# A change to a kernel

A Trainium2 kernel in raw Bass. Each change is traced through the code before it is run; then its result is given, and at the end why.

## The inputs

From the reference program:

~~~python
kernel_name = 'mk_seq_preln_d1_jaxref_r8_008e20'
~~~

The reference program's inputs, by name, type and shape:

~~~text
L0_attn_x: float32 [32, 256, 128]
L0_attn_W_in: float32 [512, 128]
L0_attn_conv_w: float32 [256, 1, 4]
L0_attn_conv_b: float32 [256]
L0_attn_W_gate: float32 [96, 256]
L0_attn_W_delta: float32 [256, 64]
L0_attn_delta_bias: float32 [256]
L0_attn_A_log: float32 [256, 16]
L0_attn_D: float32 [256]
L0_attn_W_out: float32 [128, 256]
L0_ffn_gate_w: float32 [8, 128]
L0_ffn_w_gate: float32 [8, 128, 176]
L0_ffn_w_up: float32 [8, 128, 176]
L0_ffn_w_down: float32 [8, 176, 128]
L0_ffn_sw_gate: float32 [128, 352]
L0_ffn_sw_up: float32 [128, 352]
L0_ffn_sw_down: float32 [352, 128]
~~~

## The kernel

This version passes the check below. Parts that the changes do not touch are left out, as marked.

~~~python
import math
from contextlib import ExitStack
import concourse.bass as bass
from concourse import mybir
ALU = mybir.AluOpType
ACT = mybir.ActivationFunctionType
AX = mybir.AxisListType
F32 = mybir.dt.float32
F32R = mybir.dt.float32r
P = 128
SEQS, T, DIM = 32, 256, 128
HIDDEN, STATES, RANK, TAPS = 256, 16, 64, 4
HALVES = HIDDEN // P
TILES = T // P
GS = 4
CB = P // GS
JB = P // CB
SG = STATES // GS
GROUPS = HALVES * SG
GATES = RANK + 2 * STATES
EXPERTS, WIDTH, SHARED = 8, 176, 352
ROUTED = EXPERTS * WIDTH
FEATURES = ROUTED + SHARED
RCHUNKS = ROUTED // P
CHUNKS = -(-FEATURES // P)
LAST = FEATURES - (CHUNKS - 1) * P
NSH = CHUNKS - RCHUNKS
PADDED = CHUNKS * P
PAIRS = CHUNKS // 2
COMBS = 1 + (RCHUNKS - 1) // 2
PARTS = 2
# ... lines 32 to 34 left out
LOW = 32
FILL = 6
RX, RU, RI, RS, RR, RP = 5, 3, 4, 3, 3, 3
OWN = (0, 4)
OTHERS = GROUPS - len(OWN)
GATE_BANK = [0, 2, 1, 0, 0, 0, 0]
UP_BANK = [1, 0, 2, 1, 1, 2, 1]
EARLY = 4
COMB_BANK = [0, 1, 0, 1, 0, 1]
# ... lines 44 to 57 left out
def build(nc, x, W_in, conv_w, conv_b, W_gate, W_delta, delta_bias, A_log, Dskip, W_out,
          gate_w, w_gate, w_up, w_down, sw_gate, sw_up, sw_down, out):
    with ExitStack() as ctx:
        def sb(name, shape, dt=F32):
            return ctx.enter_context(nc.sbuf_tensor(name, shape, dt))
        def sem(name):
            return ctx.enter_context(nc.semaphore(name))
        features = sb("features", [P, CHUNKS, T])
        state = sb("state", [P, RS, JB, T])
        read = sb("read", [P, RR, JB, T])
        read_own = sb("read_own", [P, JB, T])
        rep = [sb(f"rep{i}", [P, JB, 2, T]) for i in range(RP)]
        scratch = features[:].rearrange("p c t -> p (c t)")
        wconv_rows = scratch[:, 0:1024].rearrange("p (c k d) -> p c k d", c=HALVES, k=TAPS)
        win_rows = scratch[:, 1024:1536].rearrange("p (c d) -> p c d", d=DIM)
        wgate_rows = scratch[0:GATES, 1536:1792]
        wout_rows = scratch[:, 1792:2048]
        wdelta_rows = scratch[:, 2048:2176].rearrange("p (c r) -> p c r", c=HALVES)
        router_rows = scratch[0:EXPERTS, 2176:2304]
# ... lines 77 to 84 stand in the diff
        neg_a = sb("neg_a", [P, HALVES * JB * SG])
        skip = sb("skip", [P, HALVES, P])
        eps = sb("eps", [P, 1])
        wconv = [sb(f"wconv{i}", [DIM, HALVES, TAPS, P], F32R) for i in range(PARTS)]
        wo = [sb(f"wo{i}", [DIM, HALVES, P], F32R) for i in range(PARTS)]
        wg = sb("wg", [P, HALVES, GATES])
        wdelta = sb("wdelta", [GATES + 1, HALVES, P])
        wout = sb("wout", [P, HALVES, DIM])
        router = sb("router", [DIM, EXPERTS])
        router_parts = [sb(f"router_part{i}", [DIM, EXPERTS], F32R) for i in range(PARTS)]
        ffn_gate = [sb(f"ffn_gate{i}", [DIM, PADDED], F32R) for i in range(PARTS)]
        ffn_up = [sb(f"ffn_up{i}", [DIM, PADDED], F32R) for i in range(PARTS)]
        ffn_down = sb("ffn_down", [P, CHUNKS, DIM])
        ident = sb("ident", [P, P])
        neg_identr = sb("neg_identr", [P, P], F32R)
        sum_sel = sb("sum_sel", [P, CB])
        csel = sb("csel", [LOW + EXPERTS, ROUTED], F32R)
# ... lines 102 to 114 left out
        z_sb = sb("z_sb", [P, HALVES, T])
        dd = sb("dd", [P, HALVES, 2, T])
# ... lines 117 to 134 left out
        decay_ps = ctx.enter_context(nc.psum_tensor("decay_ps", [P, 2, JB, T], F32))
        banks = [ctx.enter_context(nc.psum_tensor(f"work{i}_ps", [P, 512], F32)) for i in range(3)]
# ... lines 137 to 139 left out
        proj_ps = banks[0][:, 0:TILES * DIM]
        delta_ps = banks[1][:].rearrange("p (c t) -> p c t", c=HALVES)
        combT_ps = banks[1][0:LOW + EXPERTS, 0:T]
        gate_ps = banks[2]
        xnT_ps = banks[2][:, 0:T]
        conv_ps = banks[2]
        g_ps = banks[2][0:GATES, 0:T]
        z_ps = banks[2][:].rearrange("p (c t) -> p c t", c=HALVES)
        xn2T_ps = banks[2][:, 0:T]
        logit_ps = banks[2][:, 0:16].rearrange("p (j e) -> p j e", j=TILES)
        marked_ps = banks[1][:, 0:TILES * (FILL + EXPERTS)].rearrange("p (j e) -> p j e", j=TILES)
# ... lines 151 to 156 stand in the diff
        ffn_loaded = sem("ffn_loaded")
        padded = sem("padded")
        ffn_high = sem("ffn_high")
        ffn_ready = sem("ffn_ready")
# ... lines 161 to 166 stand in the diff
        stats_done = sem("stats_done")
        ln1_var = sem("ln1_var")
        ln2_var = sem("ln2_var")
# ... lines 170 to 187 left out
        z_mm = sem("z_mm")
        z_copied = sem("z_copied")
        delta_done = sem("delta_done")
        du_done = sem("du_done")
        dd_done = sem("dd_done")
# ... lines 193 to 221 left out
        hc_done = sem("hc_done")
        down_mm = sem("down_mm")
        result_done = sem("result_done")
# ... lines 225 to 233 stand in the diff
            (router_rows, gate_w),
            (vector_rows[0:HALVES, :], conv_b.rearrange("(c p) -> c p", p=P)),
            (wdelta[GATES:GATES + 1, :, :], delta_bias.rearrange("(o c p) -> o c p", o=1, p=P)),
            (vector_rows[HALVES:, :], Dskip.rearrange("(c p) -> c p", p=P)),
        ]
        for g in range(SG):
            setup_loads.append((a_log_rows[g * HALVES * JB:(g + 1) * HALVES * JB, :].rearrange("b (c s) -> b c s", s=GS),
                                A_log.rearrange("(b c) (g s) -> g b c s", c=CB, s=GS)[g]))
        ffn_loads = [
            (gate_staged[:, NSH * P:].rearrange("d (e f) -> d e f", e=EXPERTS), w_gate.rearrange("e d f -> d e f")),
            (gate_staged[:, 0:SHARED], sw_gate),
            (up_staged[:, NSH * P:].rearrange("d (e f) -> d e f", e=EXPERTS), w_up.rearrange("e d f -> d e f")),
            (up_staged[:, 0:SHARED], sw_up),
            (ffn_down[:, NSH:, :], w_down.rearrange("e f d -> (e f) d").rearrange("(c p) d -> p c d", p=P)),
            (ffn_down[:, 0:NSH - 1, :], sw_down[0:SHARED - LAST, :].rearrange("(c p) d -> p c d", p=P)),
            (ffn_down[0:LAST, NSH - 1, :], sw_down[SHARED - LAST:, :]),
# ... lines 250 to 267 stand in the diff
                if on(1):
                    n = k + 1
                    sp.wait_ge(bc_out, 16 * (n + 1))
                    sp.wait_ge(inject_done, count(GROUPS * k))
                    sp.wait_ge(read_done, count(OTHERS * k))
                    sp.wait_ge(read_own_done, count(len(OWN) * k))
                    for which, landed in enumerate((b_in, c_in)):
                        rows_of = bc_dram[:, which, :, :].rearrange("s g t -> s (g t)")
                        sp.dma_start(bc[n % 2][:, which, :, :].rearrange("p g t -> p (g t)"),
                                     rows_of.unsqueeze(0).broadcast_to([CB, GS, SG * T])).then_inc(landed, 16)
                if on(-3):
                    n = k - 3
                    sp.wait_ge(result_done, n + 1)
                    sp.dma_start(out_t[n], result[n % 2][:]).then_inc(stored[n % 2], 16)
                if on(4):
                    n = k + 4
                    sp.wait_ge(x1_done, count(n - RX + 1))
                    sp.dma_start(x_in[n % RX][:], x_t[n]).then_inc(x_loaded[n % RX], 16)
                if on(1):
# ... lines 287 to 292 stand in the diff
                        for j in range(JB):
# ... lines 294 to 306 stand in the diff
        def _(pool):
            pool.memset(ident[:], 0.0).then_inc(ident_steps, 1)
            pool.memset(sum_sel[:], 1.0).then_inc(ident_steps, 1)
            pool.memset(csel_rows, 0.0).then_inc(ident_steps, 1)
            pool.wait_ge(ident_steps, 3)
            pool.affine_select(out=ident[:], in_=ident[:], compare_op=ALU.not_equal, fill=1.0, base=0,
                               pattern=[[-1, P]], channel_multiplier=1).then_inc(consts, 1)
            pool.affine_select(out=sum_sel[:], in_=sum_sel[:], compare_op=ALU.is_ge, fill=0.0, base=0,
                               pattern=[[-GS, CB]], channel_multiplier=1).then_inc(ident_steps, 1)
            pool.wait_ge(ident_steps, 4)
# ... lines 317 to 334 stand in the diff
                    at = GROUPS * n + q
                    if g == 0:
                        pool.wait_ge(rep_in[half], 16 * JB * (n + 1))
# ... lines 338 to 341 left out
                    b_all = bc[n % 2][:, 0, g, :].unsqueeze(1).broadcast_to([P, JB, T])
                    pool.tensor_tensor(inject[:, at % RI], du_all, b_all, ALU.mult).then_inc(inject_done, 1)
                def read_group(n, q):
                    half, g = divmod(q, SG)
# ... lines 346 to 350 left out
                    c_all = bc[n % 2][:, 1, g, :].unsqueeze(1).broadcast_to([P, JB, T])
                    pool.tensor_tensor(read[:, at % RR], state[:, at % RS], c_all, ALU.mult).then_inc(read_done, 1)
# ... lines 353 to 370 left out
                if on(3) or on(-1):
                    pool.wait_ge(ln_rstd, k + 4)
                    pool.tensor_tensor(shift[:], neg_mean[:], rstd[:], ALU.mult).then_inc(ln_shift, 1)
                if on(1):
                    inject_group(k + 1, 0)
# ... lines 376 to 397 stand in the diff
                    at = PAIRS * f + p
                    act.wait_ge(ffg_mm, at + 1)
                    act.wait_ge(h_done, count(at - 1))
                    act.activation(g_silu[p % 2][:], banks[GATE_BANK[p]][:], ACT.Silu).then_inc(silu_done, 1)
                def decays(n, q):
                    half, g = divmod(q, SG)
                    at = GROUPS * n + q
                    if g == 0:
                        act.wait_ge(rep_in[half], 16 * JB * (n + 1))
                    if (q - 2) % GROUPS in OWN:
                        act.wait_ge(decay_zero, owned_before(at - 1) + 1)
                    else:
                        act.wait_ge(state_done, count(at - 1))
                    for j in range(JB):
                        col = (g * HALVES + half) * JB + j
                        last = act.activation(decay_ps[:, at % 2, j, 1:T], rep[(HALVES * n + half) % RP][:, j, 0, 1:T], ACT.Exp,
                                              scale=neg_a[:, col:col + 1])
                    last.then_inc(decay_done, 1)
# ... lines 416 to 420 left out
                if on(2):
# ... lines 422 to 424 left out
                    for j in range(TILES):
                        last = act.activation(xn[:, j, :], x_in[n % RX][:, j, :], ACT.Identity, scale=rstd[:, j:j + 1],
                                              bias=shift[:, j:j + 1])
                    last.then_inc(ln1_done, 1)
# ... lines 429 to 431 left out
                if on(1):
                    n = k + 1
                    act.wait_ge(gate_mm, n + 1)
# ... lines 435 to 441 stand in the diff
                    act.activation(expd[:], shifted[:, :, FILL:], ACT.Exp).then_inc(expd_done, 1)
                    act.wait_ge(comb_steps, 4 * f)
                    act.activation(scores[:, :, 1, :], shifted[:, :, FILL:], ACT.Exp, bias=small[:, 0:1]).then_inc(expd_done, 1)
                if on(0):
                    decays(k, 2)
                if on(2):
                    n = k + 2
                    act.wait_ge(xnT_mm, n + 1)
                    act.wait_ge(gate_mm, n)
# ... lines 451 to 457 stand in the diff
                    act.copy(ffn_up[0][:], up_staged).then_inc(ffn_high, 1)
                if on(-2):
                    act.wait_ge(combT_mm, f + 1)
                    act.wait_ge(cb_mm, COMBS * f)
                    act.copy(combT[:], combT_ps).then_inc(combT_done, 1)
                if on(2):
# ... lines 464 to 472 stand in the diff
                    act.wait_ge(du_done, n)
                    if on(-2):
                        act.wait_ge(combT_done, f + 1)
                    act.activation(delta_ps, z_sb[:], ACT.Softplus).then_inc(delta_done, 1)
                if on(2) or on(-2):
# ... lines 478 to 484 stand in the diff
                        act.wait_ge(rep_in[half], 16 * JB * n)
                    act.copy(dd[:, :, 0, :], delta_ps).then_inc(dd_done, 1)
# ... lines 487 to 492 stand in the diff
                                              bias=conv_bias[:, half:half + 1])
                    last.then_inc(u_done, 1)
                if on(-2):
                    silu(5)
                if on(2):
                    n = k + 2
                    act.wait_ge(g_mm, n + 1)
# ... lines 500 to 505 stand in the diff
                    act.preload_act_table_set("natural_log_exp_and_others")
                if on(0):
                    decays(k, 5)
                if on(3) or on(-1):
# ... lines 510 to 517 left out
                    act.activation(rstd[:], log_var[:], ACT.Exp, scale=-0.5).then_inc(ln_rstd, 1)
                if on(0):
                    decays(k, 6)
                if on(-1):
                    n = k - 1
                    act.wait_ge(ln_shift, k + 4)
                    act.wait_ge(xn2T_mm, n)
                    for j in range(TILES):
                        last = act.activation(xn2[:, j, :], x1[n % 2][:, j, :], ACT.Identity,
# ... lines 527 to 533 stand in the diff
                    act.copy(z_sb[:], z_ps).then_inc(z_copied, 1)
                if on(0):
                    decays(k, 7)
                if on(-1):
                    n = k - 1
                    act.wait_ge(xn2T_mm, n + 1)
                    act.wait_ge(ffu_mm, count(PAIRS * (n - 1)))
# ... lines 541 to 550 stand in the diff
                dve.memset(part[:, 0:TAPS - 1].bitcast(F32), 0.0).then_inc(prep, 1)
            dve.memset(comb_parts[:].bitcast(F32), 0.0).then_inc(prep, 1)
            dve.memset(mean_var[:], 1.0).then_inc(prep, 1)
            dve.memset(eps[:], EPS).then_inc(prep, 1)
            dve.memset(shifted[:], 2.0).then_inc(prep, 1)
# ... lines 556 to 593 stand in the diff
                    at = GROUPS * k + q
                    dve.wait_ge(decay_done, at + 1)
                    dve.wait_ge(inject_done, at + 1)
                    decays = decay_ps[:, at % 2].rearrange("p j t -> p (j t)")
                    if q in OWN:
                        to = decays
                    else:
                        dve.wait_ge(read_done, count(others(k, q) - RS + 1))
                        to = state[:, others(k, q) % RS].rearrange("p j t -> p (j t)")
                    dve.tensor_tensor_scan(to, decays,
                                           inject[:, at % RI].rearrange("p j t -> p (j t)"), 0.0,
                                           ALU.mult, ALU.add).then_inc(state_done, 1)
                def read_own_group(q):
# ... lines 607 to 612 left out
                    dve.tensor_tensor(read_own[:], decay_ps[:, q % 2], c_all, ALU.mult).then_inc(read_own_done, 1)
                    dve.wait_ge(read_own_done, at + 1)
                    dve.memset(decay_ps[:, q % 2, :, 0:1], 0.0).then_inc(decay_zero, 1)
# ... lines 616 to 622 left out
                def weigh(i):
                    chunks = comb_chunks(i)
                    to = features[:, chunks[0]:chunks[-1] + 1, :].rearrange("p c t -> p (c t)")
# ... lines 626 to 649 left out
                if on(-2):
# ... lines 651 to 666 left out
                    dve.scalar_tensor_tensor(out=comb_ps, in0=picked, scalar=SCALE,
                                             in1=inv_ps.unsqueeze(2).broadcast_to([P, TILES, EXPERTS]), op0=ALU.mult,
                                             op1=ALU.mult).then_inc(comb_steps, 1)
                    dve.wait_ge(comb_steps, 4 * f + 4)
                    dve.wait_ge(combT_mm, f)
                    dve.tensor_copy(comb_parts[:, :, 0:EXPERTS], comb_ps).then_inc(comb_split, 1)
# ... lines 673 to 678 left out
                if on(-2):
                    dve.wait_ge(comb_split, 2 * f + 1)
                    dve.tensor_tensor(comb_parts[:, :, LOW:], comb_ps, comb_parts[:, :, 0:EXPERTS].bitcast(F32),
                                      ALU.subtract).then_inc(comb_split, 1)
# ... lines 683 to 685 left out
                if on(-1):
                    n = k - 1
                    dve.wait_ge(proj_mm, n + 1)
                    dve.wait_ge(result_done, count(k - 2))
                    dve.tensor_tensor(x1[n % 2][:].rearrange("p j d -> p (j d)"), proj_ps,
# ... lines 691 to 703 stand in the diff
                    dve.tensor_tensor(ffn_up[1][:], up_staged, ffn_up[0][:].bitcast(F32),
                                      ALU.subtract).then_inc(ffn_ready, 1)
                if on(0):
                    take_y(k, 0)
                if on(3):
# ... lines 709 to 711 left out
                    for j in range(TILES):
                        last = dve.bn_stats(stats1[:, j, :], x_in[n % RX][:, j, :])
                    last.then_inc(stats_done, 1)
# ... lines 715 to 719 left out
                if on(-1):
# ... lines 721 to 723 left out
                    for j in range(TILES):
                        last = dve.bn_stats(stats2[:, j, :], x1[n % 2][:, j, :])
                    last.then_inc(stats_done, 1)
# ... lines 727 to 730 left out
                if on(-1):
                    n = k - 1
                    dve.wait_ge(stats_done, min(k + 4, SEQS) + n + 1)
# ... lines 734 to 749 left out
                if on(-1):
# ... lines 751 to 754 left out
                    dve.tensor_tensor(shifted[:, :, FILL:], logit_ps, top[:].unsqueeze(2).broadcast_to([P, TILES, EXPERTS]),
                                      ALU.subtract).then_inc(shifted_done, 1)
                if on(-2):
                    weigh(5)
                if on(-1):
                    n = k - 1
# ... lines 761 to 786 stand in the diff
                    half, g = divmod(q, SG)
                    at = GROUPS * n + q
                    if g == 0:
                        pe.matmul(y_ps, skip[:, half, :], u[n % RU][:, half, :], start=True, stop=False,
# ... lines 791 to 794 left out
                    else:
                        pe.wait_ge(read_done, others(n, q) + 1)
                        products = read[:, others(n, q) % RR]
                    for j in range(JB):
                        last = pe.matmul(y_ps[j * CB:(j + 1) * CB, :], sum_sel[:], products[:, j, :],
                                         start=False, stop=(g == SG - 1), skip_group_check=True)
                    last.then_inc(sum_done, 1)
                def gates(p, n):
                    for side in range(2):
                        chunk = 2 * p + side
                        for w, d in PRODUCTS:
                            last = pe.matmul(banks[GATE_BANK[p]][:, side * T:(side + 1) * T],
                                             ffn_gate[w][:, chunk * P:(chunk + 1) * P], xn2T_parts[n % 2][d][:],
                                             start=(w + d == 0), stop=(d == 1))
                    last.then_inc(ffg_mm, 1)
                def ups(p, n):
                    for side in range(2):
                        chunk = 2 * p + side
                        for w, d in PRODUCTS:
                            last = pe.matmul(banks[UP_BANK[p]][:, side * T:(side + 1) * T],
# ... lines 815 to 819 left out
                def spread_comb(i):
                    pe.wait_ge(combT_done, f + 1)
                    for at, chunk in enumerate(comb_chunks(i)):
                        last = pe.matmul(banks[COMB_BANK[i]][:, at * T:(at + 1) * T], csel[:, (chunk - NSH) * P:(chunk - NSH + 1) * P],
                                         combT[:], start=True, stop=True)
                    last.then_inc(cb_mm, 1)
                def down(chunk, n):
# ... lines 827 to 829 left out
                    else:
                        pe.wait_ge(hc_done, COMBS * n + (chunk - NSH + 1) // 2 + 1)
                    fresh = chunk == 0 and not on(0)
                    for j in range(TILES):
                        last = pe.matmul(down_ps[:, j * DIM:(j + 1) * DIM], features[0:r, chunk, j * P:(j + 1) * P],
                                         ffn_down[0:r, chunk, :], start=fresh and j == 0, stop=(chunk == CHUNKS - 1),
                                         skip_group_check=True)
                    last.then_inc(down_mm, 1)
# ... lines 838 to 850 left out
                    gates(3, f)
                if on(1):
                    n = k + 1
# ... lines 854 to 859 stand in the diff
                            last = pe.matmul(gate_ps[:, half * T:(half + 1) * T], wo[w][:, half, :],
                                             xnT_parts[d][:, TAPS - 1:], start=(w + d == 0), stop=(d == 1))
                    last.then_inc(gate_mm, 1)
# ... lines 863 to 865 left out
                if on(-3):
                    pe.wait_ge(y_taken, HALVES * min(k, SEQS))
                    for chunk in (11, 12, 13):
                        down(chunk, f - 1)
                if on(-1):
# ... lines 871 to 876 left out
                    for j in range(TILES):
                        for half in range(HALVES):
                            last = pe.matmul(proj_ps[:, j * DIM:(j + 1) * DIM], y_gated[:, half, j * P:(j + 1) * P],
                                             wout[:, half, :], start=(half == 0), stop=(half == HALVES - 1))
                    last.then_inc(proj_mm, 1)
                if on(2):
# ... lines 883 to 886 left out
                    for j in range(TILES):
                        last = pe.matmul(xnT_ps[:, j * P:(j + 1) * P], xn[:, j, :], ident[:], start=(j == 0), stop=False,
                                         skip_group_check=True)
                    last.then_inc(xnT_mm, 1)
                if on(-2):
                    pe.wait_ge(comb_split, 2 * f + 2)
                    for j in range(TILES):
                        last = pe.transpose(combT_ps[:, j * P:(j + 1) * P], comb_parts[:, j, :].bitcast(F32), ident[:])
                    last.then_inc(combT_mm, 1)
                if on(0):
                    pe.wait_ge(result_done, count(k - 2))
                    pe.wait_ge(y_taken, HALVES * k)
# ... lines 899 to 911 stand in the diff
                            for tap in range(TAPS):
                                last = pe.matmul(conv_ps[:, half * T:(half + 1) * T], wconv[w][:, half, tap, :],
                                                 xnT_parts[d][:, tap:tap + T], start=(w + d + tap == 0),
                                                 stop=(d == 1 and tap == TAPS - 1))
                    last.then_inc(conv_mm, 1)
# ... lines 917 to 926 left out
                if on(-2):
                    pe.wait_ge(silu_done, pair(4))
                    gates(5, f)
                    if on(1):
                        pe.wait_ge(dd_done, k + 2)
                        pe.wait_ge(du_done, k + 2)
                    else:
                        pe.wait_ge(combT_done, f + 1)
# ... lines 935 to 940 stand in the diff
                                         stop=(half == HALVES - 1))
                    last.then_inc(g_mm, 1)
# ... lines 943 to 957 left out
                if on(-2):
# ... lines 959 to 962 left out
                    if not on(0):
                        pe.wait_ge(y_taken, HALVES * SEQS)
# ... lines 965 to 972 left out
                if on(2):
# ... lines 974 to 977 left out
                    for half in range(HALVES):
                        last = pe.matmul(z_ps[:, half, :], wdelta[:, half, :], g_sb[:], start=True, stop=True)
# ... lines 980 to 1008 left out
                if on(-1):
                    n = k - 1
                    pe.wait_ge(xn2T_low, n + 1)
                    for j in range(TILES):
                        for w, d in PRODUCTS:
                            last = pe.matmul(logit_ps[:, j, :], xn2T_parts[n % 2][d][:, j * P:(j + 1) * P],
                                             router_parts[w][:], start=(w + d == 0), stop=(d == 1))
                    last.then_inc(logit_mm, 1)
# ... lines 1017 to 1024 left out
                if on(-1):
                    n = k - 1
                    pe.wait_ge(xn2T_low, n + 1)
                    if k == 1:
                        pe.wait_ge(ffn_ready, PARTS)
                        pe.wait_ge(ffn_loaded, 16 * len(ffn_loads))
# ... lines 1031 to 1036 left out
                    if k == 1:
                        pe.wait_ge(ffn_ready, PARTS)
                        pe.wait_ge(ffn_loaded, 16 * len(ffn_loads))
                    if on(-2):
                        pe.wait_ge(hc_done, COMBS * (f + 1))
                    else:
# ... lines 1043 to 1049 stand in the diff
def kernel(**inputs):
    import numpy as _np
    import concourse.bacc as _bacc
# ... lines 1053 to 1060 left out
    args.append(nc.dram_tensor("out_0_dram", (SEQS, T, DIM), _mybir.dt.float32, kind="ExternalOutput").ap())
# ... lines 1062 to 1064 left out
~~~

## The check

Each version is built for the chip and then run in the instruction-level simulator with its race detector on. The run must end, and the outputs must be finite and agree with the reference within bounds. A version can fail by a data race, a semaphore race, a deadlock, NaN or inf, wrong values, a read of memory that it has not written, or a refusal by the build. The simulator fills memory that was never written with NaN and refuses most reads of bytes that still belong to an earlier tile.

## Change 1, to the kernel above

~~~diff
--- before.py
+++ after.py
@@ -77,8 +77,8 @@
         vector_rows = scratch[0:2 * HALVES, 2304:2432]
         a_log_rows = scratch[0:HALVES * JB * SG, 2432:2560]
         csel_rows = rep[0][:].rearrange("p b w t -> p (b w t)")[0:LOW + EXPERTS, 0:ROUTED]
-        gate_staged = state[:].rearrange("p b j t -> p (b j t)")[:, 0:PADDED]
-        up_staged = read[:].rearrange("p b j t -> p (b j t)")[:, 0:PADDED]
+        gate_staged = scratch[:, 0:PADDED]
+        up_staged = scratch[:, PADDED:2 * PADDED]
         taps = sb("taps", [P, HALVES, TAPS])
         conv_bias = sb("conv_bias", [P, HALVES])
         skip_d = sb("skip_d", [P, HALVES])
@@ -151,6 +151,7 @@
         inv_ps = banks[1][:, 36:38]
         comb_ps = banks[1][:, 48:64].rearrange("p (j e) -> p j e", j=TILES)
         bc_dram = nc.dram_tensor("bc_rows", (GS, 2, SG, T), F32).ap()
+        conv_loaded = sem("conv_loaded")
         w_loaded = sem("w_loaded")
         ident_steps = sem("ident_steps")
         consts = sem("consts")
@@ -161,6 +162,9 @@
         prep = sem("prep")
         prep_a = sem("prep_a")
         turned = sem("turned")
+        neg_ready = sem("neg_ready")
+        conv_ready = sem("conv_ready")
+        act_weights = sem("act_weights")
         weights_ready = sem("weights_ready")
         decay_zero = sem("decay_zero")
         x_loaded = [sem(f"x_loaded{i}") for i in range(RX)]
@@ -225,9 +229,11 @@
         stored = [sem(f"stored{i}") for i in range(2)]
         x_t = x.rearrange("n (j p) d -> n p j d", p=P)
         out_t = out.rearrange("n (j p) d -> n p j d", p=P)
-        setup_loads = [
+        conv_loads = [
             (win_rows, W_in.rearrange("(c p) d -> p c d", p=P)),
             (taps[:], conv_w.rearrange("(c p) o k -> p c (o k)", p=P)),
+        ]
+        setup_loads = [
             (wgate_rows, W_gate),
             (wdelta_rows, W_delta.rearrange("(c p) r -> p c r", p=P)),
             (wout_rows, W_out),
@@ -250,18 +256,23 @@
         ]
         def count(value):
             return max(value, 0)
-        def steps(body):
-            for k in range(-3, SEQS + 3):
-                body(k, lambda lag, k=k: 0 <= k + lag < SEQS)
+        def step(body, k):
+            body(k, lambda lag: 0 <= k + lag < SEQS)
+        def steps(body, first):
+            for k in range(first, SEQS + 3):
+                step(body, k)
         turned_ps = decay_ps[:].rearrange("p w (g h) t -> p (w g) (h t)", h=2)
         turned_vectors = banks[0][:, 16:16 + 2 * HALVES]
         turned_a = banks[0][:, 32:32 + HALVES * JB * SG]
-        HIGH_STEPS = 4 * HALVES + 7 + HALVES
-        WEIGHT_STEPS = HIGH_STEPS + 3 * HALVES + 1
+        ACT_WEIGHTS = 4 * HALVES
+        EARLY_WEIGHTS = 4
+        WEIGHTS = EARLY_WEIGHTS + 1 + HALVES + 1 + HALVES + 1
         block = ctx.enter_context(nc.Block())
         @block.sync
         def _(sp):
             sp.dma_start(x_in[0][:], x_t[0]).then_inc(x_loaded[0], 16)
+            for to, source in conv_loads:
+                sp.dma_start(to, source).then_inc(conv_loaded, 16)
             for to, source in setup_loads:
                 sp.dma_start(to, source).then_inc(w_loaded, 16)
             def body(k, on):
@@ -287,6 +298,8 @@
                     n = k + 1
                     sp.wait_ge(dd_done, n + 1)
                     sp.wait_ge(du_done, n + 1)
+                    if n == 0:
+                        sp.wait_ge(weights_ready, WEIGHTS)
                     for half in range(HALVES):
                         sp.wait_ge(decay_done, count(SG * (HALVES * n + half - RP + 1)))
                         sp.wait_ge(inject_done, count(SG * (HALVES * n + half - RP + 1)))
@@ -294,13 +307,17 @@
                             source = dd[j * CB:(j + 1) * CB, half, :, :].rearrange("c w t -> c (w t)")
                             sp.dma_start(rep[(HALVES * n + half) % RP][:, j, :, :].rearrange("p w t -> p (w t)"),
                                          source.unsqueeze(1).broadcast_to([CB, GS, 2 * T])).then_inc(rep_in[half], 16)
+                if k == -1:
+                    sp.wait_ge(turned, 2)
+                    for to, source in ffn_loads:
+                        sp.dma_start(to, source).then_inc(ffn_loaded, 16)
                 if on(2):
                     n = k + 2
                     sp.wait_ge(g_done, n + 1)
                     sp.wait_ge(b_in, 16 * n)
                     sp.wait_ge(c_in, 16 * n)
                     sp.dma_start(bc_dram.rearrange("s w g t -> (w g) s t"), g_sb[RANK:GATES, :]).then_inc(bc_out, 16)
-            steps(body)
+            steps(body, -3)
             for b in range(2):
                 sp.wait_ge(stored[b], 16 * (SEQS // 2))
         @block.gpsimd
@@ -317,18 +334,6 @@
             pool.affine_select(out=sum_sel[:], in_=sum_sel[:], compare_op=ALU.is_ge, fill=0.0, base=GS - 1,
                                pattern=[[GS, CB]], channel_multiplier=-1).then_inc(consts, 1)
             pool.wait_ge(consts, 2)
-            for part, first in enumerate((0, LOW)):
-                expert_rows = csel_rows[first:first + EXPERTS, :]
-                pool.memset(expert_rows, 1.0).then_inc(ident_steps, 1)
-                pool.wait_ge(ident_steps, 5 + 2 * part)
-                pool.affine_select(out=expert_rows, in_=expert_rows, compare_op=ALU.is_ge, fill=0.0, base=0,
-                                   pattern=[[1, ROUTED]], channel_multiplier=-WIDTH).then_inc(ident_steps, 1)
-                pool.wait_ge(ident_steps, 6 + 2 * part)
-                pool.affine_select(out=expert_rows, in_=expert_rows, compare_op=ALU.is_ge, fill=0.0, base=WIDTH - 1,
-                                   pattern=[[-1, ROUTED]], channel_multiplier=WIDTH).then_inc(consts, 1)
-                pool.wait_ge(consts, 3 + part)
-            for staged in (gate_staged, up_staged):
-                pool.memset(staged[:, SHARED:NSH * P], 0.0).then_inc(padded, 1)
             def body(k, on):
                 def inject_group(n, q):
                     half, g = divmod(q, SG)
@@ -376,22 +381,34 @@
                 reads(5)
                 reads(6)
                 reads(7)
-            steps(body)
+            step(body, -3)
+            for part, first in enumerate((0, LOW)):
+                expert_rows = csel_rows[first:first + EXPERTS, :]
+                pool.memset(expert_rows, 1.0).then_inc(ident_steps, 1)
+                pool.wait_ge(ident_steps, 5 + 2 * part)
+                pool.affine_select(out=expert_rows, in_=expert_rows, compare_op=ALU.is_ge, fill=0.0, base=0,
+                                   pattern=[[1, ROUTED]], channel_multiplier=-WIDTH).then_inc(ident_steps, 1)
+                pool.wait_ge(ident_steps, 6 + 2 * part)
+                pool.affine_select(out=expert_rows, in_=expert_rows, compare_op=ALU.is_ge, fill=0.0, base=WIDTH - 1,
+                                   pattern=[[-1, ROUTED]], channel_multiplier=WIDTH).then_inc(consts, 1)
+                pool.wait_ge(consts, 3 + part)
+            pool.wait_ge(turned, 2)
+            for staged in (gate_staged, up_staged):
+                pool.memset(staged[:, SHARED:NSH * P], 0.0).then_inc(padded, 1)
+            steps(body, -2)
         @block.scalar
         def _(act):
-            act.wait_ge(w_loaded, 16 * len(setup_loads))
-            for to, source in ffn_loads:
-                act.dma_start(to, source).then_inc(ffn_loaded, 16)
-            act.wait_ge(turned, 1)
-            act.activation(neg_a[:], turned_a, ACT.Exp).then_inc(prep_a, 1)
-            for half in range(HALVES):
-                cols = slice(half * P, (half + 1) * P)
-                act.copy(wo[0][:, half, :], turned_ps[:, 2, cols]).then_inc(weights_ready, 1)
-                act.copy(wout[:, half, :], turned_ps[:, 2, (2 + half) * P:(3 + half) * P]).then_inc(weights_ready, 1)
-                act.copy(wg[:, half, :], turned_ps[:, 3, half * P:half * P + GATES]).then_inc(weights_ready, 1)
-                act.copy(wdelta[0:RANK, half, :],
-                         turned_ps[0:RANK, 3, (2 + half) * P:(3 + half) * P]).then_inc(weights_ready, 1)
-            act.wait_ge(weights_ready, WEIGHT_STEPS)
+            def copy_weights():
+                act.wait_ge(turned, 2)
+                for half in range(HALVES):
+                    cols = slice(half * P, (half + 1) * P)
+                    act.copy(wg[:, half, :], turned_ps[:, 3, half * P:half * P + GATES]).then_inc(act_weights, 1)
+                    act.copy(wdelta[0:RANK, half, :],
+                             turned_ps[0:RANK, 3, (2 + half) * P:(3 + half) * P]).then_inc(act_weights, 1)
+                    act.copy(wo[0][:, half, :], turned_ps[:, 2, cols]).then_inc(act_weights, 1)
+                    act.copy(wout[:, half, :], turned_ps[:, 2, (2 + half) * P:(3 + half) * P]).then_inc(act_weights, 1)
+                act.wait_ge(weights_ready, EARLY_WEIGHTS)
+                act.activation(neg_a[:], turned_a, ACT.Exp).then_inc(prep_a, 1)
             def body(k, on):
                 f = k - 2
                 def silu(p):
@@ -435,7 +452,7 @@
                     act.wait_ge(y_taken, count(HALVES * (n - 1)))
                     act.activation(gate[n % 2][:].rearrange("p c t -> p (c t)"), gate_ps[:],
                                    ACT.Silu).then_inc(gate_done, 1)
-                if on(2) or on(0) or on(-2):
+                if k >= -1 and (on(2) or on(0) or on(-2)):
                     act.preload_act_table_set("natural_log_exp_and_others")
                 if on(-2):
                     act.wait_ge(shifted_done, f + 1)
@@ -451,7 +468,7 @@
                     act.copy(xnT_parts[0][:, TAPS - 1:], xnT_ps).then_inc(xnT_high, 1)
                 if on(0):
                     decays(k, 3)
-                if on(1) and not on(0):
+                if k == 1:
                     act.wait_ge(ffn_loaded, 16 * len(ffn_loads))
                     act.wait_ge(padded, 2)
                     act.copy(ffn_gate[0][:], gate_staged).then_inc(ffn_high, 1)
@@ -464,9 +481,15 @@
                     n = k + 2
                     act.wait_ge(xnT_rest, n + 1)
                     act.copy(xnT_parts[1][:, TAPS - 1:], xnT_ps).then_inc(xnT_low, 1)
+                if k == -2:
+                    copy_weights()
+                if k == -1:
+                    act.wait_ge(weights_ready, WEIGHTS)
+                    decays(0, 0)
+                    decays(0, 1)
                 if on(0):
                     decays(k, 4)
-                if on(1):
+                if on(1) and k >= 0:
                     act.preload_act_table_set("softplus")
                     n = k + 1
                     act.wait_ge(z_copied, n + 1)
@@ -478,7 +501,7 @@
                     act.preload_act_table_set("silu_and_others")
                 if on(-2):
                     silu(EARLY)
-                if on(1):
+                if on(1) and k >= 0:
                     n = k + 1
                     act.wait_ge(du_done, n + 1)
                     for half in range(HALVES):
@@ -487,6 +510,8 @@
                 if on(2):
                     n = k + 2
                     act.wait_ge(conv_mm, n + 1)
+                    if k == -2:
+                        act.wait_ge(weights_ready, EARLY_WEIGHTS)
                     act.wait_ge(sum_done, count(GROUPS * (n - RU) + SG + 1))
                     for half in range(HALVES):
                         last = act.activation(u[n % RU][:, half, :], conv_ps[:, half * T:(half + 1) * T], ACT.Silu,
@@ -500,6 +525,13 @@
                     act.wait_ge(bc_out, 16 * n)
                     act.wait_ge(z_mm, n)
                     act.copy(g_sb[0:GATES, :], g_ps).then_inc(g_done, 1)
+                if k == -2:
+                    act.preload_act_table_set("softplus")
+                    act.wait_ge(z_mm, 1)
+                    act.activation(delta_ps, z_ps, ACT.Softplus).then_inc(delta_done, 1)
+                    act.copy(z_sb[:], z_ps).then_inc(z_copied, 1)
+                    act.wait_ge(du_done, 1)
+                    act.copy(dd[:, :, 0, :], delta_ps).then_inc(dd_done, 1)
                 if on(-2):
                     silu(6)
                 if on(3) or on(2) or on(-1):
@@ -527,7 +559,7 @@
                                               scale=rstd[:, TILES + j:TILES + j + 1],
                                               bias=shift[:, TILES + j:TILES + j + 1])
                     last.then_inc(ln2_done, 1)
-                if on(2):
+                if on(2) and k >= -1:
                     n = k + 2
                     act.wait_ge(delta_done, n)
                     act.wait_ge(z_mm, n + 1)
@@ -541,10 +573,11 @@
                     act.copy(xn2T_parts[n % 2][0][:], xn2T_ps).then_inc(xn2T_high, 1)
                     act.wait_ge(xn2T_rest, n + 1)
                     act.copy(xn2T_parts[n % 2][1][:], xn2T_ps).then_inc(xn2T_low, 1)
-                if on(1):
+                if on(1) and k >= 0:
                     decays(k + 1, 0)
                     decays(k + 1, 1)
-            steps(body)
+            step(body, -3)
+            steps(body, -2)
         @block.vector
         def _(dve):
             for part in xnT_parts:
@@ -556,38 +589,6 @@
             dve.memset(small[:], math.log(1e-20)).then_inc(prep, 1)
             dve.memset(wdelta[RANK:GATES, :, :], 0.0).then_inc(prep, 1)
             dve.memset(g_sb[GATES:GATES + 1, :], 1.0).then_inc(prep, 1)
-            dve.wait_ge(w_loaded, 16 * len(setup_loads))
-            for half in range(HALVES):
-                for tap in range(TAPS):
-                    dve.tensor_scalar(wconv_rows[:, half, tap, :], win_rows[:, half, :],
-                                      taps[:, half, tap:tap + 1], None, ALU.mult).then_inc(prep, 1)
-            dve.wait_ge(consts, 4)
-            dve.tensor_copy(csel[:], csel_rows).then_inc(weights_ready, 1)
-            dve.tensor_scalar(neg_identr[:], ident[:], -1.0, None, ALU.mult).then_inc(weights_ready, 1)
-            dve.wait_ge(turned, 1)
-            for half in range(HALVES):
-                dve.tensor_copy(wconv[0][:, half, :, :].rearrange("d k h -> d (k h)"),
-                                turned_ps[:, half, :]).then_inc(weights_ready, 1)
-            dve.wait_ge(prep_a, 1)
-            dve.tensor_copy(router[:], banks[0][:, 0:EXPERTS]).then_inc(weights_ready, 1)
-            dve.tensor_copy(router_parts[0][:], banks[0][:, 0:EXPERTS]).then_inc(weights_ready, 1)
-            dve.tensor_copy(conv_bias[:], turned_vectors[:, 0:HALVES]).then_inc(weights_ready, 1)
-            dve.tensor_copy(skip_d[:], turned_vectors[:, HALVES:]).then_inc(weights_ready, 1)
-            dve.tensor_scalar(neg_a[:], neg_a[:], -1.0, None, ALU.mult).then_inc(weights_ready, 1)
-            dve.wait_ge(weights_ready, HIGH_STEPS)
-            dve.tensor_tensor(router_parts[1][:], router[:], router_parts[0][:].bitcast(F32),
-                              ALU.subtract).then_inc(weights_ready, 1)
-            for half in range(HALVES):
-                dve.tensor_scalar(skip[:, half, :], ident[:], skip_d[:, half:half + 1], None,
-                                  ALU.mult).then_inc(weights_ready, 1)
-            for half in range(HALVES):
-                dve.tensor_tensor(wconv[1][:, half, :, :].rearrange("d k h -> d (k h)"), turned_ps[:, half, :],
-                                  wconv[0][:, half, :, :].rearrange("d k h -> d (k h)").bitcast(F32),
-                                  ALU.subtract).then_inc(weights_ready, 1)
-                dve.tensor_tensor(wo[1][:, half, :], turned_ps[:, 2, half * P:(half + 1) * P],
-                                  wo[0][:, half, :].bitcast(F32), ALU.subtract).then_inc(weights_ready, 1)
-            dve.wait_ge(weights_ready, WEIGHT_STEPS)
-            dve.memset(decay_ps[:, :, :, 0:1], 0.0).then_inc(decay_zero, 1)
             def body(k, on):
                 f = k - 2
                 def scan(q):
@@ -691,13 +692,16 @@
                                       x_in[n % RX][:].rearrange("p j d -> p (j d)"), ALU.add).then_inc(x1_done, 1)
                 if on(0):
                     scan(4)
-                if on(1):
+                if k == -2:
+                    dve.wait_ge(delta_done, 1)
+                    dve.tensor_tensor(dd[:, :, 1, :], delta_ps, u[0][:], ALU.mult).then_inc(du_done, 1)
+                if on(1) and k >= 0:
                     n = k + 1
                     dve.wait_ge(delta_done, n + 1)
                     for half in range(HALVES):
                         dve.wait_ge(rep_in[half], 16 * JB * n)
                     dve.tensor_tensor(dd[:, :, 1, :], delta_ps, u[n % RU][:], ALU.mult).then_inc(du_done, 1)
-                if on(1) and not on(0):
+                if k == 1:
                     dve.wait_ge(ffn_high, PARTS)
                     dve.tensor_tensor(ffn_gate[1][:], gate_staged, ffn_gate[0][:].bitcast(F32),
                                       ALU.subtract).then_inc(ffn_ready, 1)
@@ -761,26 +765,68 @@
                     dve.wait_ge(shifted_done, n + 1)
                     for j in range(TILES):
                         dve.max(out=best[:, j, :], in_=shifted[:, j, :]).then_inc(best_done, 1)
-            steps(body)
+            step(body, -3)
+            dve.wait_ge(conv_loaded, 16 * len(conv_loads))
+            for half in range(HALVES):
+                for tap in range(TAPS):
+                    dve.tensor_scalar(wconv_rows[:, half, tap, :], win_rows[:, half, :],
+                                      taps[:, half, tap:tap + 1], None, ALU.mult).then_inc(prep, 1)
+            dve.wait_ge(consts, 1)
+            dve.tensor_scalar(neg_identr[:], ident[:], -1.0, None, ALU.mult).then_inc(neg_ready, 1)
+            dve.wait_ge(turned, 1)
+            for half in range(HALVES):
+                dve.tensor_copy(wconv[0][:, half, :, :].rearrange("d k h -> d (k h)"),
+                                turned_ps[:, half, :]).then_inc(conv_ready, 1)
+            dve.wait_ge(conv_ready, HALVES)
+            for half in range(HALVES):
+                dve.tensor_tensor(wconv[1][:, half, :, :].rearrange("d k h -> d (k h)"), turned_ps[:, half, :],
+                                  wconv[0][:, half, :, :].rearrange("d k h -> d (k h)").bitcast(F32),
+                                  ALU.subtract).then_inc(conv_ready, 1)
+            dve.wait_ge(turned, 2)
+            dve.tensor_copy(conv_bias[:], turned_vectors[:, 0:HALVES]).then_inc(weights_ready, 1)
+            dve.tensor_copy(skip_d[:], turned_vectors[:, HALVES:]).then_inc(weights_ready, 1)
+            dve.tensor_copy(router[:], banks[0][:, 0:EXPERTS]).then_inc(weights_ready, 1)
+            dve.tensor_copy(router_parts[0][:], banks[0][:, 0:EXPERTS]).then_inc(weights_ready, 1)
+            dve.wait_ge(weights_ready, EARLY_WEIGHTS)
+            dve.tensor_tensor(router_parts[1][:], router[:], router_parts[0][:].bitcast(F32),
+                              ALU.subtract).then_inc(weights_ready, 1)
+            for half in range(HALVES):
+                dve.tensor_scalar(skip[:, half, :], ident[:], skip_d[:, half:half + 1], None,
+                                  ALU.mult).then_inc(weights_ready, 1)
+            dve.wait_ge(prep_a, 1)
+            dve.tensor_scalar(neg_a[:], neg_a[:], -1.0, None, ALU.mult).then_inc(weights_ready, 1)
+            dve.wait_ge(act_weights, ACT_WEIGHTS)
+            for half in range(HALVES):
+                dve.tensor_tensor(wo[1][:, half, :], turned_ps[:, 2, half * P:(half + 1) * P],
+                                  wo[0][:, half, :].bitcast(F32), ALU.subtract).then_inc(weights_ready, 1)
+            dve.wait_ge(weights_ready, WEIGHTS - 1)
+            dve.memset(decay_ps[:, :, :, 0:1], 0.0).then_inc(decay_zero, 1)
+            dve.wait_ge(consts, 4)
+            dve.tensor_copy(csel[:], csel_rows).then_inc(weights_ready, 1)
+            steps(body, -2)
         @block.tensor
         def _(pe):
-            pe.wait_ge(w_loaded, 16 * len(setup_loads))
-            pe.wait_ge(consts, 4)
-            pe.wait_ge(prep, PARTS + 7 + HALVES * TAPS)
-            for half in range(HALVES):
-                cols = slice(half * P, (half + 1) * P)
-                for tap in range(TAPS):
-                    pe.transpose(turned_ps[:, half, tap * P:(tap + 1) * P], wconv_rows[:, half, tap, :], ident[:])
-                pe.transpose(turned_ps[:, 2, cols], win_rows[:, HALVES + half, :], ident[:])
-                pe.transpose(turned_ps[:, 2, (2 + half) * P:(3 + half) * P], wout_rows[:, cols], ident[:])
-                pe.transpose(turned_ps[:, 3, half * P:half * P + GATES], wgate_rows[:, cols],
-                             ident[0:GATES, 0:GATES])
-                pe.transpose(turned_ps[0:RANK, 3, (2 + half) * P:(3 + half) * P], wdelta_rows[:, half, :], ident[:])
-            pe.transpose(banks[0][:, 0:EXPERTS], router_rows, ident[0:EXPERTS, 0:EXPERTS])
-            pe.transpose(turned_vectors, vector_rows, ident[0:2 * HALVES, 0:2 * HALVES])
-            arows = HALVES * JB * SG
-            pe.transpose(turned_a, a_log_rows, ident[0:arows, 0:arows]).then_inc(turned, 1)
-            pe.wait_ge(weights_ready, WEIGHT_STEPS)
+            def turn_conv():
+                pe.wait_ge(consts, 1)
+                pe.wait_ge(prep, PARTS + 7 + HALVES * TAPS)
+                for half in range(HALVES):
+                    for tap in range(TAPS):
+                        last = pe.transpose(turned_ps[:, half, tap * P:(tap + 1) * P], wconv_rows[:, half, tap, :], ident[:])
+                last.then_inc(turned, 1)
+            def turn_rest():
+                pe.wait_ge(w_loaded, 16 * len(setup_loads))
+                pe.transpose(banks[0][:, 0:EXPERTS], router_rows, ident[0:EXPERTS, 0:EXPERTS])
+                pe.transpose(turned_vectors, vector_rows, ident[0:2 * HALVES, 0:2 * HALVES])
+                arows = HALVES * JB * SG
+                pe.transpose(turned_a, a_log_rows, ident[0:arows, 0:arows])
+                for half in range(HALVES):
+                    cols = slice(half * P, (half + 1) * P)
+                    pe.transpose(turned_ps[:, 3, half * P:half * P + GATES], wgate_rows[:, cols],
+                                 ident[0:GATES, 0:GATES])
+                    pe.transpose(turned_ps[0:RANK, 3, (2 + half) * P:(3 + half) * P], wdelta_rows[:, half, :], ident[:])
+                    pe.transpose(turned_ps[:, 2, cols], win_rows[:, HALVES + half, :], ident[:])
+                    last = pe.transpose(turned_ps[:, 2, (2 + half) * P:(3 + half) * P], wout_rows[:, cols], ident[:])
+                last.then_inc(turned, 1)
             def body(k, on):
                 f = k - 2
                 def sum_states(n, q):
@@ -854,6 +900,8 @@
                     if on(-2):
                         pe.wait_ge(h_done, pair(2))
                     else:
+                        if k == -1:
+                            pe.wait_ge(weights_ready, WEIGHTS)
                         pe.wait_ge(z_copied, n + 1)
                     for half in range(HALVES):
                         for w, d in PRODUCTS:
@@ -899,13 +947,19 @@
                     sum_states(k, 0)
                 if on(2):
                     n = k + 2
+                    if k == -2:
+                        pe.wait_ge(neg_ready, 1)
                     pe.wait_ge(xnT_high, n + 1)
                     pe.matmul(xnT_ps, neg_identr[:], xnT_parts[0][:, TAPS - 1:], start=False, stop=True,
                               skip_group_check=True).then_inc(xnT_rest, 1)
+                if k == -2:
+                    turn_rest()
                 if on(0):
                     sum_states(k, 1)
                 if on(2):
                     n = k + 2
+                    if k == -2:
+                        pe.wait_ge(conv_ready, PARTS * HALVES)
                     pe.wait_ge(xnT_low, n + 1)
                     for half in range(HALVES):
                         for w, d in PRODUCTS:
@@ -935,6 +989,8 @@
                     ups(4, f)
                 if on(2):
                     n = k + 2
+                    if k == -2:
+                        pe.wait_ge(act_weights, ACT_WEIGHTS)
                     pe.wait_ge(u_done, n + 1)
                     for half in range(HALVES):
                         last = pe.matmul(g_ps, wg[:, half, :], u[n % RU][:, half, :], start=(half == 0),
@@ -1043,7 +1099,8 @@
                         pe.wait_ge(dd_done, k + 2)
                         pe.wait_ge(du_done, k + 2)
                     ups(0, n)
-            steps(body)
+            turn_conv()
+            steps(body, -2)
 _INS = ['L0_attn_x', 'L0_attn_W_in', 'L0_attn_conv_w', 'L0_attn_conv_b', 'L0_attn_W_gate', 'L0_attn_W_delta',
         'L0_attn_delta_bias', 'L0_attn_A_log', 'L0_attn_D', 'L0_attn_W_out', 'L0_ffn_gate_w', 'L0_ffn_w_gate',
         'L0_ffn_w_up', 'L0_ffn_w_down', 'L0_ffn_sw_gate', 'L0_ffn_sw_up', 'L0_ffn_sw_down']
~~~

### Trace

1. The diff, in order.
   - `gate_staged`/`up_staged` move from `state`/`read` to `scratch` columns 0:1792 and 1792:3584.
   - New semaphores: `conv_loaded`, `neg_ready`, `conv_ready`, `act_weights`.
   - `setup_loads` is split in two. `step`/`steps(body, first)` replace `steps(body)`. New constants appear.
   - SP gets a `weights_ready` wait before the n=0 rep DMAs, and issues `ffn_loads` at k=-1.
   - Pool runs step -3 before building `csel_rows`. The pad memsets wait `turned` 2.
   - ACT runs `copy_weights` at k=-2, the first softplus, z copy and dd copy at k=-2, decays(0,0) and (0,1) at k=-1, and the FFN copies at k=1.
   - DVE runs its weight code after step -3, `du` for n=0 at k=-2, and the FFN subtracts at k=1.
   - PE runs `turn_conv`, skips step -3, and runs `turn_rest` inside k=-2, with new waits at k=-2 and k=-1.

2. Staging space. `features` has 14*256 = 3584 columns and 2*PADDED = 3584, so both views fit exactly. They overlap the setup rows (0:2560). Could a load overwrite rows still being read? PE reads all rows but `win_rows[:, 0:HALVES]` in `turn_conv` and `turn_rest`. DVE's reads and writes of `win_rows`/`wconv_rows` carry `prep` increments that PE waits for at 2+7+8 = 17. SP and Pool wait `turned` 2, behind all of it. Pads cover 352:384, loads cover 0:352 and 384:1792, so they are disjoint. Closed.

3. Could `features` be written as h while staging is still read? ACT copies both at k=1 after `ffn_loaded` 16*7 and `padded` 2. DVE waits `ffn_high` 2 and raises `ffn_ready`. PE waits `ffn_ready` 2 under `if k == 1` before the first gate and up matmuls, and an h product needs those. The write therefore follows the reads.

4. `csel_rows` lives in `rep[0]`. The rep DMA for n=0, half 0 overwrites it. SP first waits `weights_ready` 11. DVE's increments: conv_bias, skip_d, router, router_parts[0] = 4; router_parts[1] = 5; skip = 7; neg_a = 8; wo[1] = 10; csel = 11. The csel copy is last, after `consts` 4. WEIGHTS = 4+1+2+1+2+1 = 11. All increments come from DVE, so no other engine can fill the count. `wait_ge(weights_ready, WEIGHTS - 1)` means 10, met before csel.

5. PSUM banks in setup. `turned_ps[:, i]` is one 2 KiB bank of `decay_ps`. After `turned` 1, DVE reads banks 0 and 1 while `turn_rest` writes 2, 3 and work0. No bank is shared. After `turned` 2, ACT reads 3 and 2 while DVE reads work0. ACT reads `turned_a` in work0 only after `weights_ready` 4, when DVE's four reads there are done; DVE's next operations use SBUF until `prep_a`. DVE reads bank 2 for wo[1] after `act_weights` 8. The column-0 memset over all four banks follows count 10. The Trainium skill's PSUM page asks for ordering by bank and quadrant, reads included; these waits give it. PE's conv and g go to work2, where ACT's xnT reads ended at `xnT_low`.

6. Does a cycle exist at start? DVE step -3 needs only x. ACT step -3 needs DVE's variance. Pool step -3 needs `ln_rstd` 1. PE waits `consts` 1 (Pool, before step -3) and `prep` 17 (DVE after step -3), then `turned` 1. ACT k=-2 makes xn, PE makes xnT, ACT raises `xnT_high`, and PE needs `neg_ready`, which DVE raises before waiting on `turned`. Next `xnT_rest`, then `turn_rest`. ACT enters `copy_weights`, which needs `turned` 2 and `weights_ready` 4. DVE reaches 4 without ACT, then takes `prep_a` and `act_weights`. PE's conv needs `conv_ready` 4, reached before DVE waits for `turned` 2. No cycle.

7. Rest of k=-2. u waits `conv_mm` 1 and has conv_bias. g waits `act_weights` 8 and `u_done`. z uses wdelta rows 0:64 (ACT), 64:96 (memset under `prep`) and 96 (DMA under `w_loaded`), all waited by PE. ACT writes `delta_ps` (work1) from `z_ps` (work2), then copies z. DVE reads work1 after `delta_done` 1. ACT reads work1 for dd only after `du_done` 1. DVE's k=-2 statistics for n=1 come after du, and ACT needs them only after dd. Order holds.

8. Counts across the shifted sequence. `delta_done`, `du_done`, `dd_done` and `z_copied` each reach 1 at k=-2. At k=-1, `on(2)` copies z for n=1, giving `z_copied` 2. At k=0, n=1: waits `z_copied` 2 and `du_done` 1, and raises the others to 2. The guards `k >= 0` stop n=0 from repeating. At a middle trip k=10, n=11 makes count 12, as before. The last is k=30, n=31, giving 32. PE at k=-1 waits `z_copied` 1 before overwriting work2, and the n=0 delta had already consumed `z_ps`.

9. decays(0,0) and (0,1) at k=-1: ACT waits 11, hence final `neg_a` and the memset, then `rep_in[0]` 64. SP supplies that at k=-1 from k=-2 results plus `weights_ready`, none depending on later ACT work. at=0 and 1 require `state_done` 0. At k=0 the calls continue with n=1, so none is doubled or lost.

10. Waits removed from PE and ACT before step -3: `eps` and `mean_var` memsets precede DVE's statistics. A later DVE increment follows them, as the passing code's `last.then_inc` loops also rely on FIFO order. The exact LN waits are left out. `sum_sel`, `csel`, `skip`, router parts, `wout` and `wo` are first used by PE after its k=-1 wait for 11, which transitively includes `consts` 4 and `act_weights` 8. `neg_identr` has `neg_ready`.

11. Tables: `neg_a`'s Exp follows the natural-log preload at the end of k=-3. Whether left-out lines preload another set before it is unseen; the skill says a back-end pass places loads before every activation that needs one. No new operand breaks an engine rule, since softplus PSUM to PSUM in fp32 is legal for ScalarE.

12. Weighing: no fault found. The riskiest new access is the rep DMA over `csel_rows` in `rep[0]`, closed by `sp.wait_ge(weights_ready, WEIGHTS)`. Next is staging over the setup rows, closed by `wait_ge(turned, 2)`. Residual doubt lies in the left-out LN and PE waits. The forecast is that it passes.

Verdict before the run: it passes the check (chance of passing: 86 in 100).

### Result

The version passed the check.

## Why change 1 passed

A near version failed with a data race:

~~~text
PsumBankConflict: PSUM bank conflict (core 0): Activation READ(work0_ps) and the earlier DVE READ(work0_ps) both use PSUM bank 4, partitions 0-31, and nothing orders them: the earlier instruction is DVE instruction #30 and engine Activation is only synchronized with DVE instructions through #22.
Prior Instruction I-6243 : DVE TensorCopy out=[dt.float32r@router_part0_set:[[8, 128], [1, 8]]] in=[dt.float32@work0_ps_set:[[512, 128], [1, 8]]]  update:S[weights_ready]++1
Current Instruction I-2274 : ACT Activation wait:S[turned]>=2 out=[dt.float32@neg_a_set:[[32, 128], [1, 32]]] in=[dt.float32@work0_ps_set+32:[[512, 128], [1, 32]], 0, 1, 0] func=ActivationFunctionType.Exp  update:S[prep_a]++1
~~~

From that version to this one:

~~~diff
--- before.py
+++ after.py
@@ -401,5 +401,4 @@
             def copy_weights():
                 act.wait_ge(turned, 2)
-                act.activation(neg_a[:], turned_a, ACT.Exp).then_inc(prep_a, 1)
                 for half in range(HALVES):
                     cols = slice(half * P, (half + 1) * P)
@@ -409,4 +408,6 @@
                     act.copy(wo[0][:, half, :], turned_ps[:, 2, cols]).then_inc(act_weights, 1)
                     act.copy(wout[:, half, :], turned_ps[:, 2, (2 + half) * P:(3 + half) * P]).then_inc(act_weights, 1)
+                act.wait_ge(weights_ready, EARLY_WEIGHTS)
+                act.activation(neg_a[:], turned_a, ACT.Exp).then_inc(prep_a, 1)
             def body(k, on):
                 f = k - 2
@@ -799,4 +800,5 @@
                 dve.tensor_tensor(wo[1][:, half, :], turned_ps[:, 2, half * P:(half + 1) * P],
                                   wo[0][:, half, :].bitcast(F32), ALU.subtract).then_inc(weights_ready, 1)
+            dve.wait_ge(weights_ready, WEIGHTS - 1)
             dve.memset(decay_ps[:, :, :, 0:1], 0.0).then_inc(decay_zero, 1)
             dve.wait_ge(consts, 4)
~~~

The easiest place to break is `work0_ps`. After `turned` reaches 2, both DVE and ACT read that bank: DVE for `conv_bias`, `skip_d`, `router` and `router_parts[0]`, ACT for `turned_a`. Before the change, ACT's Exp came first and DVE stood behind `dve.wait_ge(prep_a, 1)` before its four reads. The change puts those reads ahead of that wait, so the order must run the other way. It does, through `act.wait_ge(weights_ready, EARLY_WEIGHTS)` in front of the Exp. Only DVE increments `weights_ready`. Its first four increments are exactly these reads, and DVE itself waits for 4 before raising the fifth.

The near version issued the Exp straight after `act.wait_ge(turned, 2)`. Its message names that Exp against DVE #30, the `router_part0` copy, both reads in bank 4, with ACT synchronized with DVE only through #22. The columns differ (0 to 7 against 32 to 63), so the bank is what collides. The message states the checker's rule. The Trainium skill's PSUM page gives the same rule for the chip by bank and quadrant, reads against reads included.

The other added line, `dve.wait_ge(weights_ready, WEIGHTS - 1)`, puts the column-0 memset after DVE's own `wo[1]` reads of bank 2. The message does not speak of it, and a version lacking only that line was not run.

The trace in hindsight. The forecast was right. Step 5 decided it: it found that ACT reads `turned_a` only after `weights_ready` 4, when DVE's four reads of work0 are done, and that DVE then stays in SBUF until `prep_a`. Step 4's count (4, 5, 7, 8, 10, 11) recounts correctly, and so do 17 for `prep` and 64 for `rep_in[0]`. Step 12 ranked another access as riskiest; the near run shows the work0 reads were the ones an earlier version got wrong. Steps 10 and 11 rested partly on left-out LN, PE and ACT lines. The pass settles those doubts for the checker only; nothing here was run on a chip.

To carry over. When setup code is reordered so that one engine's PSUM reads move ahead of the wait that used to order them, list every engine that reads that bank and find the wait giving the new order, even for reads of disjoint columns.
